# A change to a kernel

A Trainium2 kernel in Tile. Each change is traced through the code before it is run; then its result is given, and at the end why.

## The inputs

From the reference program:

~~~python
kernel_name = 'mk_adj_resnorm_d2_adj_256_4917a7'
_drawn_inputs = setup_inputs
def setup_inputs(seed: int = 0):
    np.random.seed(seed)
    _w = jnp.asarray
    def _rec_inputs():
        import jax
        import jax.numpy as jnp
        _gk = jax.random.key(seed)
        x = -0.0002928 + 1 * jax.random.normal(jax.random.fold_in(_gk, 1), (8, 2048, 256), jnp.float32)
        _a = jax.random.bernoulli(jax.random.fold_in(_gk, 2), 0.00390625, (2048, 2048))
        _a = jnp.logical_or(_a, jnp.swapaxes(_a, -1, -2))
        _a = jnp.logical_or(_a, jnp.eye(2048, dtype=bool))
        adj = _a.astype(jnp.int32)
        return x, adj
    x, adj = _rec_inputs()
    def _L0_gnn_setup():
        import jax, jax.numpy as jnp
        import numpy as np
        ALPHA = 0.2
        NEG_INF = -1000000000000.0
        key = jax.random.key(seed)
        k1, k2, k3, k4, k5 = jax.random.split(key, 5)
        B, N, C_in, C_out = (8, 2048, 256, 256)
        inp = jax.random.normal(k1, (B, N, C_in), dtype=jnp.float32)
        adj = jax.random.randint(k2, (N, N), 0, 2, dtype=jnp.int32)
        limit = 1.414 * np.sqrt(6.0 / (C_in + C_out))
        W1 = jax.random.uniform(k3, (C_in, C_out), jnp.float32, -limit, limit)
        W2 = jax.random.uniform(k4, (C_in, C_out), jnp.float32, -limit, limit)
        W3 = jax.random.uniform(k5, (C_in, C_out), jnp.float32, -limit, limit)
        return {'inp': inp, 'adj': adj, 'W1': W1, 'W2': W2, 'W3': W3}
    _L0_gnn_all = _L0_gnn_setup()
    _L0_gnn_in = {k: v for k, v in _L0_gnn_all.items() if k in ('W1', 'W2', 'W3', )}
    del _L0_gnn_all
    def _L1_gnn_setup():
        import jax, jax.numpy as jnp
        import numpy as np
        IN_DIM = 256
        OUT_DIM = 64
        NUM_HEADS = 4
        ALPHA = 0.2
        NEG_INF = -9000000000000000.0
        key = jax.random.key(seed)
        k1, k2, k3, k4 = jax.random.split(key, 4)
        B, N = (4, 2048)
        h = jax.random.normal(k1, (B, N, IN_DIM), dtype=jnp.float32)
        adj = jax.random.randint(k2, (N, N), 0, 2, dtype=jnp.int32)
        W = jax.random.normal(k3, (IN_DIM, NUM_HEADS * OUT_DIM), dtype=jnp.float32) * (1.0 / np.sqrt(IN_DIM))
        a = jax.random.normal(k4, (2 * OUT_DIM,), dtype=jnp.float32) * (1.0 / np.sqrt(2 * OUT_DIM))
        return {'h': h, 'adj': adj, 'W': W, 'a': a}
    _L1_gnn_all = _L1_gnn_setup()
    _L1_gnn_in = {k: v for k, v in _L1_gnn_all.items() if k in ('W', 'a', )}
    del _L1_gnn_all
    return {
        "x": x,
        "adj": adj,
        "L0_gnn_W1": _L0_gnn_in["W1"],
        "L0_gnn_W2": _L0_gnn_in["W2"],
        "L0_gnn_W3": _L0_gnn_in["W3"],
        "L1_gnn_W": _L1_gnn_in["W"],
        "L1_gnn_a": _L1_gnn_in["a"],
    }
def setup_inputs(seed=0):
    import zlib
    import numpy as np
    out = dict(_drawn_inputs(seed))
    spreads = {}
    factors = {}
    for name, (base, spread) in spreads.items():
        noise = np.random.default_rng([zlib.crc32(name.encode()), seed]).standard_normal(out[name].shape)
        drawn = base * np.exp(spread * noise) if base else spread * noise
        out[name] = jnp.asarray(drawn.astype(out[name].dtype))
    for name, factor in factors.items():
        out[name] = (out[name] * factor).astype(out[name].dtype)
    return out
~~~

## The kernel

This version passes the check below. Parts that the changes do not touch are left out, as marked.

~~~python
import math
from collections import deque
from contextlib import ExitStack
from functools import partial
from heapq import heappop, heappush
import concourse.bass as bass
import concourse.tile as tile
from concourse import mybir
from concourse.bass import ts
from concourse.masks import make_identity
from concourse._compat import with_exitstack
F32 = mybir.dt.float32
# ... lines 13 to 18 left out
AX = mybir.AxisListType
PSUM = bass.MemoryType.PSUM
AT = bass.IndirectOffsetOnAxis
P = 128
ALPHA = 0.2
EPS = 1e-5
H = 4
# ... lines 26 to 28 left out
UP = 2.0**60
# ... lines 30 to 32 left out
EXTRA = SLOTS[0] - MAIN
CHUNK = 2
# ... lines 35 to 42 left out
class Weights:
    def __init__(self, nc, const, tmp, ps_tile, w1, w2, w3, wq, a, C, tag, homes=None):
        KC = C // P
        self.ident = const.tile([P, P], F32, tag="ident", name=f"{tag}ident")
# ... lines 47 to 55 left out
        self.sqs = const.tile([P, KC, C + 3 * H], F32, tag="wqs", name=f"{tag}wqs")
# ... lines 57 to 64 left out
        self.of = nc, tmp, ps_tile, C, tag
    def products(self):
        nc, tmp, ps_tile, C, tag = self.of
        w12, a_bc = self.given
        KC = C // P
        wT = tmp.tile([P, 2, KC, C], F32, tag="t", name=f"{tag}wT")
        for i in range(2):
            pt = ps_tile(f"{tag}ps_w{i}")
# ... lines 73 to 90 left out
    def terms(self):
        nc, tmp, ps_tile, C, tag = self.of
        a_bc = self.given[1]
        for k in range(C // P):
            for j in range(2):
# ... lines 96 to 102 left out
                nc.vector.tensor_reduce(
                    self.wqs[:, k, C + (1 - j) * H : C + (2 - j) * H], prod, AX.X, ALU.add
                )
            nc.vector.tensor_copy(self.sqs[:, k, :H], self.wqs[:, k, C + H :])
    def rows_of(self, nc, const, j, C):
        self.wd = const.tile([P, C // P, P], F32, tag="wd", name="wd")
        nc.gpsimd.memset(self.wd, 0.0)
        for k in range(C // P):
            nc.vector.tensor_copy(
                self.wd[:, k, :].rearrange("p (h r) -> p h r", h=H)[:, :, 0],
                self.wqs[:, k, C + (1 - j) * H : C + (2 - j) * H],
            )
@with_exitstack
def fast_path(
    ctx: ExitStack,
# ... lines 118 to 127 left out
):
    nc = tc.nc
    B, N, C = x.shape
    NT = N // P
    KC = C // P
    HB = B // 2
    HC = HB * C
    MOST = 2 + MAIN // 2 + EXTRA
    HG = HB * H
    HW = HC // 2
    CD = C + H
    QW = 2 * CD
    offs = [sum(SLOTS[:t]) for t in range(NT)]
    total = sum(SLOTS)
    const = ctx.enter_context(tc.tile_pool(name="const", bufs=1))
    ring = ctx.enter_context(tc.tile_pool(name="ring", bufs=RING + MORE))
# ... lines 144 to 150 stand in the diff
    def ps_tile(name):
        return ps.tile([P, 512], F32, tag="ps", name=name)
    def acc_tile(name):
        return psa.tile([P, 512], F32, tag="acc", name=name)
    def ring_tile(name):
        return ring.tile([P, CHUNK * 2 * QW], F32, tag="ring", name=name)
    def wide_tile(name):
        return wp.tile([P, 2 * QW], F32, tag="t", name=name)
    def gather(dst, table, index):
        nc.gpsimd.indirect_dma_start(
            out=dst, out_offset=None, in_=table, in_offset=AT(ap=index, axis=0),
            bounds_check=table.shape[0] - 1, oob_is_err=False,
        )
    def scatter(group, table, index, src):
        nc.gpsimd.engine_nop()
        ins = nc.gpsimd.indirect_dma_start(
            out=table, out_offset=AT(ap=index, axis=0), in_=src, in_offset=None
        )
        tc.declare_no_dep(ins.ins, group=group, reason="no row is written twice")
        tc.add_to_no_dep_group(group, ins.ins)
    xg = [tc.dram_tile([N, HC], F32, name=f"xg_{h}") for h in range(2)]
    edges = tc.dram_tile([N, N], I16, name="edges")
    x1s = [tc.dram_tile([N, HC], F32, name=f"x1s_{h}") for h in range(2)]
    qg = [tc.dram_tile([N, 2 * QW], F32, name=f"qg_{h}") for h in range(2)]
    own_d = [tc.dram_tile([N, HG], F32, name=f"own_{h}") for h in range(2)]
    nc.scalar.preload_act_table_set("natural_log_exp_and_others")
    setup = tc.manual_schedule()
# ... lines 178 to 192 stand in the diff
        nc.sync.dma_start(r[:, :N].bitcast(I32), adj[ts(it, P), :])
        adjs.append(r)
    count = xrp.tile([P, N], I16, tag="xr", name="count")
    nc.gpsimd.iota(count, pattern=[[1, N]], base=1, channel_multiplier=0)
    ids = const.tile([P, NT], F32, tag="ids", name="ids")
    nc.gpsimd.iota(
        ids, pattern=[[P, NT]], base=0, channel_multiplier=1, allow_small_or_imprecise_dtypes=True
    )
    one = const.tile([P, 1], F32, tag="one", name="one")
    nc.gpsimd.memset(one, 1.0)
    ones = const.tile([P, P], F32, tag="ones", name="ones")
    nc.gpsimd.memset(ones, 1.0)
    deg = const.tile([P, NT], F32, tag="deg", name="deg")
    junk = hs_rows.bitcast(BF16)[:, :N]
    def numbered(r):
        v = r.bitcast(I16)[:, :N]
        nc.vector.scalar_tensor_tensor(v, r[:, :N].bitcast(I32), 0.0, count, ALU.is_gt, ALU.mult)
        return v
    bits = g_rows.rearrange("p i c -> p (i c)").bitcast(BF16)
    which = bits[:, : NT * P].rearrange("p (t d) -> p t d", t=NT)
    rest = bits[:, NT * P :]
# ... lines 214 to 220 stand in the diff
    )
    nc.vector.tensor_scalar(below, row, ids[:, 0:1], None, ALU.is_gt)
    nc.vector.tensor_scalar(down, row, -1.0, -0.5, ALU.mult, ALU.add)
    nc.gpsimd.memset(all_ones, 1.0)
    nc.gpsimd.memset(halves, 0.5)
    before_it = [acc_tile(f"before_{b}") for b in range(4)]
    def passed(it):
        for b in range(4):
            nc.tensor.matmul(
                before_it[b].rearrange("p (t d) -> p t d", t=4),
                lhsT=halves,
                rhs=above[:, it % 4].unsqueeze(1).to_broadcast([P, 4, P]),
# ... lines 233 to 235 left out
    def counted(it):
# ... lines 237 to 239 left out
        for b in range(4):
            k = min(4 * b + 3 - it, 4)
            if k > 0:
                nc.tensor.matmul(
                    before_it[b][:, (4 - k) * P :].rearrange("p (t d) -> p t d", t=k),
                    lhsT=all_ones,
                    rhs=which[:, it, :].unsqueeze(1).to_broadcast([P, k, P]),
# ... lines 247 to 283 left out
    at = xo_rows[:, NT * (NT + 1) :][:, : NT * NT].rearrange("p (t s) -> p t s", t=NT)
# ... lines 285 to 331 left out
    order = const.tile([P, NT], I32, tag="order", name="order")
# ... lines 333 to 335 left out
    orderP = const.tile([P, NT, 2], I32, tag="orderP", name="orderP")
# ... lines 337 to 344 left out
    for r in range(2):
        rr = slice(64 * r, 64 * r + 64)
        pr = ps_tile(f"ps_half_{r}")[:, :NT]
        for c in range(2):
            nc.tensor.matmul(
# ... lines 350 to 354 left out
                tile_position=(64 * r, 64 * c),
# ... lines 356 to 360 left out
    ctx.enter_context(tc.manual_schedule(engines={mybir.EngineType.Pool}))
# ... lines 362 to 367 left out
        nc.vector.tensor_scalar(listless, neg, 0.0, 0.0, ALU.is_lt, ALU.add, accum_out=found)
# ... lines 369 to 392 left out
    up = list(range(NT))[::-1]
    def root(mv, name):
        _, var = mv
# ... lines 396 to 415 left out
    def due(distance, stage, *args):
        heappush(events, (clock[0] + distance, len(stamps), partial(stage, *args)))
        stamps.append(None)
    def turn(src, name, dst):
        for i in range(2):
            pt = ps_tile(f"ps_t_{name}_{i}")
            for j in range(4):
                nc.tensor.transpose(pt[:, ts(j, P)], src[:, ts(4 * i + j, P)], ident)
            due(2, nc.scalar.copy, dst[:, ts(i, 512)], pt)
    def project(srcT, weight, name, distance, evict):
        for i in range(2):
            pp = ps_tile(f"ps_p_{name}_{i}")
            for j in range(2):
                for k in range(KC):
                    nc.tensor.matmul(
                        pp[:, ts(j, C)],
                        lhsT=srcT[:, ts((2 * i + j) * KC + k, P)],
                        rhs=weight[:, k, :],
                        start=(k == 0),
                        stop=(k == KC - 1),
                    )
            due(distance + i, evict, i, pp)
    class Part:
        def __init__(self, at, K, extra):
            self.at, self.K, self.extra = at, K, extra
            self.main = K - extra
            self.wide = self.main + (EXTRA if extra else 0)
            self.plan = [[at + self.main]] if extra else []
            for k in range(0, self.main, CHUNK):
                self.plan.append([at + i for i in range(k, min(k + CHUNK, self.main))])
# ... lines 446 to 448 left out
    class Unit:
        def __init__(self, layer, h, t):
            self.layer, self.h, self.t = layer, h, t
            self.K = SLOTS[t]
            self.name = f"{layer}_{h}_{t}"
# ... lines 454 to 456 left out
            elif layer == 0 and n >= SPLIT:
# ... lines 458 to 460 left out
            self.parts = [Part(0, n, False)]
            if n < self.K:
                self.parts.append(Part(n, self.K - n, t == 0))
            self.chunks = [[] for _ in self.parts]
            self.wx = self.gx = None
            self.placed = False
            self.done = [0] * len(self.parts)
# ... lines 468 to 475 stand in the diff
    clock = [0]
    credits = [RING]
    jobs = deque()
    def chunk_job(u, i, c):
        cols = u.parts[i].plan[c]
        n = len(cols)
        r = ring_tile(f"s_{u.name}_{i}_{c}")
        table = (xg, qg)[u.layer][u.h]
        rows = r[:, : CHUNK * table.shape[1]].rearrange("p (s w) -> p s w", s=CHUNK)
        for i_, k in enumerate(cols):
            o = offs[u.t] + k
            gather(rows[:, i_, :], table[:, :], idx[:, o : o + 1])
        u.chunks[i].append((rows, n, clock[0]))
    def pump():
        while jobs and credits[0] > 0 and jobs[0][0]():
            credits[0] -= 1
            jobs.popleft()[1]()
    listed = [False] * NT
    loaded = {}
    def list_job(t):
        r = ring_tile(f"nb_{t}")
        if t in up[:3]:
            gather(r[:, :N].bitcast(I32), adj, order[:, t : t + 1])
        else:
            gather(r.bitcast(I16)[:, :N], edges[:, :], order[:, t : t + 1])
        loaded[t] = r
    def neighbours(t):
        K, o = SLOTS[t], offs[t]
        while t not in loaded:
            yield
        at = clock[0] + 4
        while clock[0] < at:
            yield
        v = loaded[t].bitcast(I16)[:, :N]
        if t in up[:3]:
            numbered(loaded[t])
        blocks = 16 if K > 19 else 12
        some = sp.tile([P, 128], F32, tag="some", name=f"some_{t}", bufs=1)[:, : 8 * blocks]
# ... lines 514 to 535 left out
        listed[t] = True
        if t == 0:
            yield from extras(m, o)
    one_of, of_one = ones, w.given[1]
# ... lines 540 to 542 left out
    def pause(n):
        at = clock[0] + n
        while clock[0] < at:
            yield
    def extras(m, o):
        b = wide_tile("extras")
        row, lower, from_, F, G = (b[:, i * P : i * P + P] for i in range(5))
        end, far = F[:, 64:65], F[:, 65:66]
        F, G = F[:, : EXTRA + 2], G[:, : EXTRA + 2]
# ... lines 552 to 558 left out
        nc.vector.tensor_scalar(
            G[:, :EXTRA], m[:, MAIN : MAIN + EXTRA], 0.5, 0.0, ALU.is_gt, ALU.add, accum_out=end
# ... lines 561 to 563 left out
        pb = ps_tile("ps_base")
# ... lines 565 to 567 left out
        nc.vector.tensor_tensor(end, end, F[:, 0:1], ALU.add)
        nc.vector.tensor_scalar(bad[:, NT + 3 : NT + 4], end, float(P), None, ALU.is_gt)
        nc.vector.tensor_scalar(from_, row, F[:, 0:1], None, ALU.is_ge)
        nc.vector.scalar_tensor_tensor(one_of, row, end, from_, ALU.is_lt, ALU.mult)
        yield from pause(2)
        pt = ps_tile("ps_extras")
        nc.tensor.transpose(pt[:, :P], one_of, ident)
        nc.tensor.matmul(pt[:, P : P + EXTRA + 2], lhsT=one_of, rhs=F, start=True, stop=True)
        yield from pause(2)
        nc.vector.tensor_copy(of_one, pt[:, :P])
        nc.vector.tensor_copy(G, pt[:, P : P + EXTRA + 2])
        nc.vector.tensor_tensor(end, p, G[:, 0:1], ALU.subtract)
        nc.vector.tensor_scalar(place, row[:, :EXTRA], end, None, ALU.is_equal)
        nc.vector.tensor_scalar(place, place, G[:, 1:2], None, ALU.mult)
        nc.vector.tensor_tensor(F[:, 2:], G[:, 2:], place, ALU.mult)
        nc.vector.tensor_reduce(end, F[:, 2:], AX.X, ALU.add)
        nc.vector.tensor_scalar(far, G[:, 1:2], 0.5, FAR, ALU.is_lt, ALU.mult)
        nc.vector.scalar_tensor_tensor(
            idx[:, o + MAIN : o + MAIN + 1], end, 1.0, far, ALU.subtract, ALU.add
# ... lines 587 to 609 stand in the diff
            yield
        u.g = g_rows[:, u.index % 2, :]
        project(
            xT, w.A, f"g_{u.name}", 2, lambda i, pp: nc.scalar.copy(u.g[:, ts(i, 512)], pp)
        )
        for _ in range(5):
            yield
        u.ready = True
    def dots(u, rows, others, into):
        for b in range(HB):
            jt = sp.tile([P, C], BF16, tag="j", name=f"j_{u.name}_{clock[0]}_{b}", bufs=4)
            nc.vector.tensor_tensor_reduce(
                out=jt,
                in0=rows[:, ts(b, C)],
                in1=others(b),
                scale=1.0,
                scalar=0.0,
                op0=ALU.mult,
                op1=ALU.add,
                accum_out=into(b),
            )
    def logits0(u):
        while not u.ready:
            yield 0
        for i, part in enumerate(u.parts):
            n, o = f"{u.name}_{i}", offs[u.t] + part.at
            K = part.wide
            if i == 0:
                both = ep.tile([P, 2, HB, MOST], F32, tag="e", name=f"e_{n}")
            e = both[:, i, :, : 1 + K + 1]
            if part.extra:
                yield from extra_logits0(u, i, e)
            for k in range(part.main):
                if i == 0 and k == part.main - 4 and u.parts[-1].extra:
                    due(0, spread_g, u)
                c, s = part.where(k)
                while len(u.chunks[i]) <= c:
                    yield 0
                while clock[0] < u.chunks[i][c][2] + 3:
# ... lines 649 to 682 left out
    def extra_logits0(u, i, e):
# ... lines 684 to 686 left out
        while clock[0] < u.chunks[i][0][2] + 3:
# ... lines 688 to 697 left out
        nc.vector.tensor_tensor(
            ex,
            x.unsqueeze(2).to_broadcast([P, HB, EXTRA]),
            place.unsqueeze(1).to_broadcast([P, HB, EXTRA]),
            ALU.mult,
        )
        def to_rows():
            pe = ps_tile(f"ps_xe_{u.name}")[:, : HB * EXTRA]
            nc.tensor.matmul(
                pe, lhsT=of_one, rhs=b[:, 16 : 16 + HB * EXTRA], start=True, stop=True
# ... lines 708 to 716 left out
    def weights0(u, i, K, e, m):
        p = v = e[:, :, 1 : 1 + K]
        sm = sp.tile([P, HG], F32, tag="s1", name=f"s_{u.name}_{i}")[:, :HB]
        if i:
            v = e[:, :, 1 : 2 + K]
            nc.vector.tensor_tensor(e[:, :, 1 + K], e[:, :, 0], u.s[0], ALU.mult)
        nc.vector.tensor_reduce(sm, v, AX.X, ALU.add)
        if i == len(u.parts) - 1:
            nc.vector.reciprocal(sm, sm)
            v = e[:, :, : 1 + K] if i else p
            nc.vector.tensor_tensor(
# ... lines 728 to 734 stand in the diff
        u.p[i] = p
    def extra_weights0(u, p):
        pw = ps_tile(f"ps_xw_{u.name}")[:, : HB * EXTRA].rearrange("p (b k) -> p b k", b=HB)
        nc.tensor.matmul(pw, lhsT=one_of, rhs=p, start=True, stop=True)
        def select():
            b = wide_tile(f"xw_{u.name}")
            x, wx = b[:, 16 : 16 + HB * EXTRA].rearrange("p (b k) -> p b k", b=HB), b[:, :HB]
            nc.vector.tensor_tensor(
                x, pw, place.unsqueeze(1).to_broadcast([P, HB, EXTRA]), ALU.mult
            )
# ... lines 745 to 753 stand in the diff
            for c in range(2):
                nc.tensor.matmul(
                    pf[64 * c : 64 * c + 64],
                    lhsT=ident[rr, rr],
                    rhs=f[rr, ts(c, G)],
                    start=True,
                    stop=True,
                    tile_position=(64 * r, 64 * c),
# ... lines 762 to 801 stand in the diff
                while u.p[i] is None:
                    yield 0
                if u.layer == 1:
# ... lines 805 to 814 stand in the diff
                if part.extra:
# ... lines 816 to 828 stand in the diff
                    yield 1
    def scaled(u, i, part):
        chunks = -(-part.main // CHUNK)
        def rows_of(c):
            rows, n, _ = u.chunks[i][c]
            v = rows[:, :n, :].rearrange("p s (b w) -> p (s b) w", b=HB)
# ... lines 835 to 839 left out
        def by_columns(c, a):
            _, v, pv = operands(c, u.ps[i])
            for g in range(H):
                nc.scalar.activation(
                    v[:, a, g, :], v[:, a, g, :], AF.Copy, scale=pv[:, a, g : g + 1]
                )
        for c in range(chunks):
# ... lines 847 to 850 left out
            if c % SHARE != SHARE - 1:
                nc.vector.tensor_tensor(
                    v, v, pv.unsqueeze(3).to_broadcast([P, n, H, D]), ALU.mult
# ... lines 854 to 856 left out
        if part.extra:
            while u.wx is None:
                yield 0
            n, v = rows_of(0)
            wx = u.wx.rearrange("p (b g) -> p b g", b=HB)
            nc.vector.tensor_tensor(
                v, v, wx.unsqueeze(3).to_broadcast([P, n, H, D]), ALU.mult
            )
# ... lines 865 to 913 stand in the diff
            u.st = sp.tile([P, 2, nc.vector.BN_STATS_DIM], F32, tag="st", name=f"st_{n}")
# ... lines 915 to 921 stand in the diff
            )
            if i == 1:
                mv = u.st.rearrange("p i (b s) -> p (i b) s", s=3)
                u.mv = mv[:, :, 1], mv[:, :, 2]
                rested[u.index] = clock[0]
                due(2, roots)
# ... lines 928 to 934 left out
        def norms(b0):
            for b in (b0, b0 + 1):
                normalise(u.yb, u.yb, b, *u.scales)
            if b0:
                nc.sync.dma_start(x1s[h][ts(t, P), :], u.y)
                due(2, turn_x)
        def turn_x():
            u.x1T = wide_tile(f"x1T_{n}")
            turn(u.y, f"x1_{n}", u.x1T)
# ... lines 944 to 991 stand in the diff
        nc.sync.dma_start(u.own, own_d[h][ts(t, P), :])
        u.ready = True
        yield
    def logits1(u):
        while not u.ready:
            yield 0
        for i, part in enumerate(u.parts):
            n = f"{u.name}_{i}"
            so = u.own.rearrange("p (b g) -> p b g", b=HB)
            e = ep.tile([P, part.wide + 2 * i, HG], F32, tag="e", name=f"e_{n}")
            for c in range(len(part.plan)):
                while len(u.chunks[i]) <= c:
                    yield 0
                while clock[0] < u.chunks[i][c][2] + 5:
                    yield 0
                rows, ns, _ = u.chunks[i][c]
                if part.extra and c == 0:
                    extra_logits1(u, i, e, rows)
                    yield 1
                    continue
                k = i + (c - part.extra) * CHUNK
                nc.vector.tensor_tensor(
                    e[:, k : k + ns, :].rearrange("p s (b g) -> p s b g", b=HB),
                    rows[:, :ns, :].rearrange("p s (b w) -> p s b w", b=HB)[:, :, :, C:],
                    so.unsqueeze(1).to_broadcast([P, ns, HB, H]),
                    ALU.add,
                )
                yield ns
            while part.extra and not u.placed:
# ... lines 1021 to 1023 left out
    def extra_logits1(u, i, e, rows):
        k, wide = i + u.parts[i].main, [P, EXTRA, HG]
        b = wide_tile(f"xe_{u.name}")
        x, ex = b[:, :HG], b[:, HG : HG + EXTRA * HG]
        nc.vector.tensor_copy(
            x.rearrange("p (b g) -> p b g", b=HB),
            rows[:, 0, :].rearrange("p (b w) -> p b w", b=HB)[:, :, C:],
# ... lines 1031 to 1050 left out
    def maxima1(u, i, part, e):
        K = part.wide
# ... lines 1053 to 1068 left out
    def weights1(u, i, part, e):
        K, main = part.wide, part.main
# ... lines 1071 to 1078 left out
        if i == len(u.parts) - 1:
# ... lines 1080 to 1085 left out
            for k in range((SHARE - 1) * CHUNK, main, SHARE * CHUNK):
                own = p[:, k : min(k + CHUNK, main), :]
                normal(own, own)
            if part.extra:
                own = p[:, main:K, :]
                normal(own, own)
                due(1, extra_weights1, u, own)
            if i:
                nc.vector.tensor_tensor(e[:, 0, :], e[:, 0, :], sm, ALU.mult)
                due(2, spread_shares, u, e[:, 0, :])
        else:
            nc.vector.tensor_copy(pw, p)
        u.s.append(sm)
        u.p[i], u.ps[i] = pw, p
    def extra_weights1(u, p):
        pw = ps_tile(f"ps_xw_{u.name}")[:, : EXTRA * HG]
# ... lines 1102 to 1104 left out
        def select():
            b = wide_tile(f"xw_{u.name}")
            x, wx = b[:, HG : HG + EXTRA * HG].rearrange("p (k c) -> p k c", k=EXTRA), b[:, :HG]
            nc.vector.tensor_tensor(
                x,
                pw.rearrange("p (k c) -> p k c", k=EXTRA),
                place.unsqueeze(2).to_broadcast([P, EXTRA, HG]),
                ALU.mult,
            )
            nc.vector.tensor_reduce(wx, x.rearrange("p k c -> p c k"), AX.X, ALU.add)
            u.wx = wx
        due(2, select)
    def share_of_first(u):
        u.v = wide_tile(f"v_{u.name}")[:, :HC]
        for r in range(2):
            nc.vector.tensor_tensor(
                u.v[:, ts(r, HW)].rearrange("p (a d) -> p a d", d=D),
                u.accs[0][r].rearrange("p (a d) -> p a d", d=D),
                u.fs[:, r, :].unsqueeze(2).to_broadcast([P, HG // 2, D]),
                ALU.mult,
# ... lines 1125 to 1131 stand in the diff
            for k in range(part.K):
                while u.done[i] <= (k // CHUNK if k < part.main else -(-part.main // CHUNK)):
                    yield 0
                if acc is None:
                    acc = [acc_tile(f"acc_{u.name}_{i}_{r}") for r in range(2)]
# ... lines 1137 to 1145 stand in the diff
                    share_of_first(u)
                yield 1
            u.accs.append(acc)
    def after1(u):
        h, t, n = u.h, u.t, u.name
        u.xf = u.xr.rearrange("p r c -> p (r c)")
        u.yb = u.xf.rearrange("p (b c) -> p b c", b=HB)
        u.st = sp.tile([P, 2, nc.vector.BN_STATS_DIM], F32, tag="st", name=f"st_{n}")
        split = len(u.parts) == 2
        def whole():
            u.r = u.accs[-1]
            if split:
                u.r = [u.v[:, ts(r, HW)] for r in range(2)]
                for r in range(2):
                    nc.vector.tensor_tensor(u.r[r], u.r[r], u.accs[1][r], ALU.add)
        def exponentials():
            u.ex = wide_tile(f"ex_{n}")[:, :HC]
            for r in range(2):
                nc.scalar.activation(u.ex[:, ts(r, HW)], u.r[r], AF.Exp)
        def below():
            nc.scalar.activation(u.ex, u.ex, AF.Relu, bias=one, scale=-1.0)
        def less():
            nc.vector.tensor_tensor(u.xf, u.xf, u.ex, ALU.subtract)
        def above(r):
            nc.vector.scalar_tensor_tensor(
                u.xr[:, r, :], u.r[r], 0.0, u.xr[:, r, :], ALU.max, ALU.add
# ... lines 1172 to 1202 left out
        at = 4 if split else 2
        due(2, whole)
        due(at, exponentials)
        due(at + 1, below)
        due(at + 4, less)
        due(at + 5, above, 0)
        due(at + 6, above, 1)
    units = [Unit(0, h, t) for h in range(2) for t in up]
    mixed = up[:8] + up[15:] + up[8:15]
    units += [Unit(1, 0, t) for t in mixed] + [Unit(1, 1, t) for t in mixed[::-1]]
    for j, u in enumerate(units):
        if j == 0:
            for t in up[:3]:
                jobs.append((lambda: True, lambda t=t: list_job(t)))
        elif j + 2 < NT:
            t = up[j + 2]
            jobs.append((lambda: True, lambda t=t: list_job(t)))
        for i, part in enumerate(u.parts):
            for c in range(len(part.plan)):
                jobs.append(
                    (
                        lambda u=u, x=part.extra and c == 0: listed[u.t]
                        and (u.layer == 0 or tabled[0] >= NT * (u.h + 1))
# ... lines 1226 to 1229 left out
    for j, u in enumerate(units):
        u.index = j
    before = (before0, before1)
    logits = (logits0, logits1)
    sums = (sums0, sums1)
    ahead, opened, owned, rested = [0.0], [0], [0], {}
    def all_logits():
        for u in units:
            yield from logits[u.layer](u)
            scored[0] += 1
    stream = all_logits()
    drawing, drawn = weighted(), [0]
    queues = [deque() for _ in range(3)]
# ... lines 1243 to 1250 stand in the diff
        while late and late[0][0] <= clock[0]:
            late.popleft()[1]()
        while events and events[0][0] <= clock[0]:
            heappop(events)[2]()
        if drawn[0] < AHEAD:
            drawn[0] += next(drawing, 0)
        for _ in range(2):
            if ahead[0] < limit:
                ahead[0] += next(stream, 0)
        for queue in queues:
            for _ in range(min(len(queue), 2)):
                if queue and next(queue[0], queue) is queue:
                    queue.popleft()
        clock[0] += 1
# ... lines 1265 to 1270 left out
    for t in up[:3]:
        lists.append(neighbours(t))
    for u in units[:3]:
        starts.append(before[u.layer](u))
    for j, u in enumerate(units):
        begun = False
        if 0 < j and j + 2 < NT:
            lists.append(neighbours(up[j + 2]))
        if j == NT:
            ends.append(checks())
        ends_of = [u.K - part.at - part.K for part in u.parts]
        follow = [part.K for part in u.parts[1:] + units[min(j + 1, len(units) - 1)].parts[:1]]
        while len(ends) > 1:
            tick(0)
        if 2 <= j < 10:
            b, i = divmod(j - 2, 2)
            n = ts(i, N // 2)
            nc.gpsimd.dma_start(xg[1][n, ts(b, C)], x[HB + b, n])
        opened[0] = j
        left = float(u.K)
        for share in sums[u.layer](u):
# ... lines 1292 to 1316 left out
):
    nc = tc.nc
    B, N, C = x.shape
    NT = N // P
    KC = C // P
    NCH = N // 512
    const = ctx.enter_context(tc.tile_pool(name="gconst", bufs=1))
# ... lines 1324 to 1329 left out
    ep = ctx.enter_context(tc.tile_pool(name="gepi", bufs=2))
    sp = ctx.enter_context(tc.tile_pool(name="gsmall", bufs=8))
    ps = ctx.enter_context(tc.tile_pool(name="gps", bufs=3, space=PSUM))
    psa = ctx.enter_context(tc.tile_pool(name="gpsa", bufs=2, space=PSUM))
    def ps_tile(name):
        return ps.tile([P, 1024], F32, tag="ps", name=name)
# ... lines 1336 to 1340 left out
    ident = w.ident
# ... lines 1342 to 1346 left out
    def batch(b):
# ... lines 1348 to 1352 left out
        def transpose_rows(dst, name):
            for g in range(NT // 4):
                pt = ps_tile(f"gps_x_{name}_{g}").rearrange("p (k n) -> p k n", k=KC)
# ... lines 1356 to 1362 left out
        def transpose_p(t, name):
            pT = ptp.tile([P, NT, P], F32, tag="pT", name=f"gpT_{name}")
            for half in range(2):
                pt = ps_tile(f"gps_t_{name}_{half}").rearrange("p (j n) -> p j n", n=P)
# ... lines 1367 to 1370 left out
        def masked_max(t, it, name):
            mx = sp.tile([P, 1], F32, tag="mx", name=f"gmx_{name}")
            nc.vector.tensor_tensor_reduce(
# ... lines 1374 to 1376 left out
                scale=UP,
# ... lines 1378 to 1394 left out
        xT = [wide_tile(f"gxT_{k}") for k in range(KC)]
# ... lines 1396 to 1423 left out
        for it in range(NT):
# ... lines 1425 to 1442 left out
            acc = psa.tile([P, 512], F32, tag="acc", name=f"gacc0_{it}")[:, :C]
            for j in range(NT):
                nc.tensor.matmul(
                    acc, lhsT=pT[:, j, :], rhs=h3[:, j, :], start=(j == 0), stop=(j == NT - 1)
# ... lines 1447 to 1454 left out
        xT = [wide_tile(f"gx1T_{k}") for k in range(KC)]
# ... lines 1456 to 1471 left out
        for g in range(NT // 2):
            pq = ps_tile(f"gps_q_{g}").rearrange("p (j d) -> p j d", j=2)
# ... lines 1474 to 1492 left out
        for it in range(NT):
            sm = sp.tile([P, H], F32, tag="sm1", name=f"gsm1_{it}")
            acc = psa.tile([P, 512], F32, tag="acc", name=f"gacc1_{it}")[:, :C]
# ... lines 1496 to 1553 left out
def kernel(**inputs):
# ... lines 1555 to 1561 left out
    for name in _INS:
        v = _np.ascontiguousarray(inputs[name])
        arrays[f"in_{name}_dram"] = v
        args.append(
            nc.dram_tensor(
# ... lines 1567 to 1570 left out
    args.append(nc.dram_tensor("out_0_dram", shape, F32, kind="ExternalOutput").ap())
# ... lines 1572 to 1575 left out
~~~

## The check

Each version is built for the chip and then run in the instruction-level simulator with its race detector on. The run must end, and the outputs must be finite and agree with the reference within bounds. A version can fail by a data race, a semaphore race, a deadlock, NaN or inf, wrong values, a read of memory that it has not written, or a refusal by the build. The simulator fills memory that was never written with NaN and refuses most reads of bytes that still belong to an earlier tile. Tile gives a tile its slot at its first write; tiles of one tag take their slots in the order in which the code first writes them, while other ready work may be reordered; a deadlock over slots is found when the kernel is built. The race detector takes semaphore waits and drains, with what follows from them, as order. Queue order serves between TensorE's matmuls and transposes, except in the row-tile case below; on another engine it does not order a compute instruction's write after an earlier compute instruction's read, whatever the distance. It also counts as data races, when nothing orders them, two engines on one PSUM bank and 32-partition quadrant, reads included; two matmuls from different row tiles of one tiling mode into one bank and quadrant; and two Pool instructions in which different Q7 cores both read or both write the same 16 partitions, the cores being counted from each operand's start partition. A wait on an engine's compute instruction covers its earlier compute instructions. Most reads of SBUF or PSUM bytes last written under another tensor's name are refused, padding included.

## Change 1, to the kernel above

~~~diff
--- before.py
+++ after.py
@@ -144,7 +144,7 @@
     xrp = ctx.enter_context(tc.tile_pool(name="xres", bufs=4))
     wp = ctx.enter_context(tc.tile_pool(name="wide", bufs=4))
     ep = ctx.enter_context(tc.tile_pool(name="e", bufs=3))
-    dp = ctx.enter_context(tc.tile_pool(name="diag", bufs=4))
+    dp = ctx.enter_context(tc.tile_pool(name="diag", bufs=8))
     sp = ctx.enter_context(tc.tile_pool(name="small", bufs=4))
     ps = ctx.enter_context(tc.tile_pool(name="ps", bufs=4, space=PSUM))
     psa = ctx.enter_context(tc.tile_pool(name="psa", bufs=4, space=PSUM))
@@ -178,15 +178,18 @@
     setup.__enter__()
     held = [ring_tile(f"held_{i}") for i in range(MORE)]
     kept = held[2][:, : 2 * KC * C].rearrange("p (i k c) -> p i k c", i=2, k=KC)
-    q_rows = held[2][:, 2 * KC * C :][:, : 2 * (QW + 2 * H)].rearrange("p (r w) -> p r w", r=2)
+    q_rows = held[2][:, 2 * KC * C :][:, : 2 * QW + 4 * H]
     w = Weights(nc, const, wp, ps_tile, w1, w2, w3, wq, a, C, "", (kept[:, 0], kept[:, 1]))
     ident = w.ident
     g_rows = held[0][:, : 2 * HC].rearrange("p (i c) -> p i c", i=2)
     xo_rows, hs_rows = held[1][:, :HC], held[1][:, HC : 2 * HC]
     for r in held[:2]:
         nc.gpsimd.memset(r[:, 2 * HC :], 0.0)
-    twice = const.tile([P, 64], F32, tag="twice", name="twice")
-    nc.vector.tensor_tensor(twice, ident[:, :64], ident[:, 64:], ALU.add)
+    four = const.tile([P, 64], F32, tag="four", name="four")
+    nc.vector.tensor_tensor(four, ident[:, :64], ident[:, 64:], ALU.add)
+    nc.vector.tensor_tensor(four[:, :32], four[:, :32], four[:, 32:], ALU.add)
+    four, within = four[:, :32], four[:, 32:36]
+    nc.vector.tensor_reduce(within, ident.rearrange("p (r n) -> p r n", r=4), AX.X, ALU.add)
     adjs = []
     for it in range(NT):
         r = ring_tile(f"adj_{it}")
@@ -214,7 +217,7 @@
     below, all_ones, halves = (rest[:, ts(i, P)] for i in range(3))
     above = rest[:, 3 * P : 7 * P].rearrange("p (i d) -> p i d", i=4)
     homes = rest[:, 7 * P :][:, : 3 * NT * NT].rearrange("p (t f s) -> p t f s", t=NT, f=3)
-    spare = q_rows.rearrange("p r w -> p (r w)")
+    spare = q_rows
     row, down = (spare[:, ts(i, P)] for i in range(2))
     nc.gpsimd.iota(
         row, pattern=[[1, P]], base=0, channel_multiplier=0, allow_small_or_imprecise_dtypes=True
@@ -468,8 +471,8 @@
             self.p = [None] * len(self.parts)
             self.ps = [None] * len(self.parts)
             self.m, self.s, self.diags = [], [], []
-            self.xo = None
-            self.ready = self.turned = False
+            self.xr = self.fs = None
+            self.ready = False
     scored, tabled = [0], [0]
     late = deque()
     events, stamps = [], []
@@ -587,23 +590,18 @@
         )
         numbered_extras[0] = True
     def own_rows(u):
-        u.xo = xo_rows
-        gather(u.xo, xg[u.h][:, :], order[:, u.t : u.t + 1])
+        if u.index % 5 == 3:
+            u.xr = xo_rows
+        else:
+            u.xr = xrp.tile([P, HC], F32, tag="xr", name=f"xr_{u.name}")
+        gather(u.xr, xg[u.h][:, :], order[:, u.t : u.t + 1])
     def before0(u):
-        while u.xo is None:
+        while u.xr is None:
             yield
-        xo = u.xo
-        u.xr = xrp.tile([P, 2, HW], F32, tag="xr", name=f"xr_{u.name}")
-        for r in range(2):
-            for c in range(2):
-                nc.sync.dma_start(
-                    u.xr[64 * c : 64 * c + 64, r, :], xo[64 * r : 64 * r + 64, ts(c, HW)]
-                )
         for _ in range(4):
             yield
         xT = wide_tile(f"xT_{u.name}")
-        turn(xo, f"x_{u.name}", xT)
-        u.turned = True
+        turn(u.xr, f"x_{u.name}", xT)
         for _ in range(4):
             yield
         while scored[0] < u.index - 1:
@@ -728,7 +726,14 @@
                 v, v, sm.unsqueeze(2).to_broadcast([P, HB, v.shape[2]]), ALU.mult
             )
             if i:
-                due(2, spread_shares, u, e[:, :, 0])
+                f = sp.tile([P, HB, 4], F32, tag="f0", name=f"f_{u.name}", bufs=1)
+                nc.vector.tensor_tensor(
+                    f,
+                    e[:, :, 0].unsqueeze(2).to_broadcast([P, HB, 4]),
+                    within.unsqueeze(1).to_broadcast([P, HB, 4]),
+                    ALU.mult,
+                )
+                due(1, shares0, u, f)
             if u.parts[i].extra:
                 due(2, extra_weights0, u, p[:, :, K - EXTRA :])
         u.s.append(sm)
@@ -745,9 +750,25 @@
             nc.vector.tensor_reduce(wx, x, AX.X, ALU.add)
             u.wx = wx
         due(2, select)
+    def shares0(u, f):
+        pf = ps_tile(f"ps_f_{u.name}")[:, :4]
+        for b in range(HB):
+            nc.tensor.matmul(
+                pf[32 * b : 32 * b + 32],
+                lhsT=four,
+                rhs=f[:, b, :],
+                start=True,
+                stop=True,
+                tile_position=(0, 32 * b),
+            )
+        def out():
+            fs = sp.tile([P, 4], F32, tag="fs0", name=f"fs_{u.name}", bufs=2)
+            nc.scalar.copy(fs, pf)
+            u.fs = fs
+        due(2, out)
     def spread_shares(u, f):
-        G = 2 if u.layer == 0 else HG // 2
-        fs = sp.tile([P, 2, G], F32, tag=f"f{u.layer}", name=f"f_{u.name}", bufs=2 - u.layer)
+        G = HG // 2
+        fs = sp.tile([P, 2, G], F32, tag="f1", name=f"f_{u.name}", bufs=1)
         for r in range(2):
             rr = slice(64 * r, 64 * r + 64)
             pf = ps_tile(f"ps_f_{u.name}_{r}")[:, :G]
@@ -762,40 +783,52 @@
                 )
             due(2, nc.scalar.copy, fs[:, r, :], pf)
         u.fs = fs
-    def add_slot(acc, k, K, rows, diag):
-        for j in range(1 if diag is None else 2):
+    def add_slot0(acc, rows, diag, first, last):
+        for b in range(HB):
+            for r in range(4):
+                rr = slice(32 * r, 32 * r + 32)
+                nc.tensor.matmul(
+                    acc[r][32 * b : 32 * b + 32, :C],
+                    lhsT=diag[rr, b, :],
+                    rhs=rows[rr, ts(b, C)],
+                    start=first,
+                    stop=last,
+                    tile_position=(32 * r, 32 * b),
+                )
+    def add_slot(acc, k, K, rows):
+        for c in range(2):
+            for r in range(2):
+                rr = slice(64 * r, 64 * r + 64)
+                nc.tensor.matmul(
+                    acc[r][64 * c : 64 * c + 64, :],
+                    lhsT=ident[rr, rr],
+                    rhs=rows[rr, ts(c, 2 * CD)].rearrange("p (j w) -> p j w", j=2)[:, :, :C],
+                    start=(k == 0),
+                    stop=(k == K - 1),
+                    tile_position=(64 * r, 64 * c),
+                )
+    def add_extra0(acc, rows, diags):
+        for r in range(4):
+            for b in range(HB):
+                nc.tensor.matmul(
+                    acc[r][32 * b : 32 * b + 32, :C],
+                    lhsT=diags[r][:, b, :],
+                    rhs=rows[:, ts(b, C)],
+                    start=False,
+                    stop=False,
+                    tile_position=(0, 32 * b),
+                )
+    def add_extra(acc, rows):
+        for r in range(2):
             for c in range(2):
-                for r in range(2):
-                    rr = slice(64 * r, 64 * r + 64)
-                    if diag is None:
-                        out, lhsT = acc[r][64 * c : 64 * c + 64, :], ident[rr, rr]
-                        rhs = rows[rr, ts(c, 2 * CD)].rearrange("p (j w) -> p j w", j=2)[:, :, :C]
-                    else:
-                        out, lhsT = acc[r][64 * c : 64 * c + 64, ts(j, C)], diag[rr, 2 * c + j, :]
-                        rhs = rows[rr, ts(2 * c + j, C)]
-                    nc.tensor.matmul(
-                        out,
-                        lhsT=lhsT,
-                        rhs=rhs,
-                        start=(k == 0 and j == 0),
-                        stop=(k == K - 1 and (j == 1 or diag is None)),
-                        tile_position=(64 * r, 64 * c),
-                    )
-    def add_extra(acc, rows, lhsT, width):
-        for r in range(2):
-            for j in range(2 * C // width):
-                for c in range(2):
-                    rhs = rows[:, ts(2 * c + j, C)]
-                    if width > C:
-                        rhs = rows[:, ts(c, 2 * CD)].rearrange("p (j w) -> p j w", j=2)[:, :, :C]
-                    nc.tensor.matmul(
-                        acc[r][64 * c : 64 * c + 64, ts(j, width)],
-                        lhsT=lhsT(r, c, j),
-                        rhs=rhs,
-                        start=False,
-                        stop=(j == 2 * C // width - 1),
-                        tile_position=(0, 64 * c),
-                    )
+                nc.tensor.matmul(
+                    acc[r][64 * c : 64 * c + 64, :],
+                    lhsT=of_one[:, ts(r, 64)],
+                    rhs=rows[:, ts(c, 2 * CD)].rearrange("p (j w) -> p j w", j=2)[:, :, :C],
+                    start=False,
+                    stop=True,
+                    tile_position=(0, 64 * c),
+                )
     def weighted():
         for u in units:
             for i, part in enumerate(u.parts):
@@ -805,10 +838,10 @@
                     yield from scaled(u, i, part)
                     continue
                 for k in range(part.main):
-                    diag = dp.tile([P, HB, 64], F32, tag="dg", name=f"dg_{u.name}_{i}_{k}")
+                    diag = dp.tile([P, HB, 32], F32, tag="dg", name=f"dg_{u.name}_{i}_{k}")
                     for b in range(HB):
                         nc.scalar.activation(
-                            diag[:, b, :], twice, AF.Copy, scale=u.p[i][:, b, k : k + 1]
+                            diag[:, b, :], four, AF.Copy, scale=u.p[i][:, b, k : k + 1]
                         )
                     u.diags.append(diag)
                     yield 1
@@ -816,13 +849,13 @@
                     while u.wx is None:
                         yield 0
                     both = []
-                    for r in range(2):
+                    for r in range(4):
                         both.append(
-                            dp.tile([P, HB, 64], F32, tag="dg", name=f"dg_{u.name}_x_{r}")
+                            dp.tile([P, HB, 32], F32, tag="dg", name=f"dg_{u.name}_x_{r}")
                         )
                         for b in range(HB):
                             nc.scalar.activation(
-                                both[r][:, b, :], of_one[:, ts(r, 64)], AF.Copy,
+                                both[r][:, b, :], of_one[:, ts(r, 32)], AF.Copy,
                                 scale=u.wx[:, b : b + 1],
                             )
                     u.diags.append(both)
@@ -865,49 +898,53 @@
             u.done[i] = chunks + 1
             yield 1
     def sums0(u):
-        u.accs = []
+        u.hs = hs_rows
         for i, part in enumerate(u.parts):
             acc = None
             for k in range(part.K):
                 while len(u.diags) <= part.at + k:
                     yield 0
                 if acc is None:
-                    acc = [acc_tile(f"acc_{u.name}_{i}_{r}") for r in range(2)]
+                    acc = [acc_tile(f"acc_{u.name}_{i}_{r}") for r in range(4)]
                 diag = u.diags[part.at + k]
                 c, s = part.where(k) if k < part.main else (0, 0)
                 rows, n, _ = u.chunks[i][c]
                 if k < part.main:
-                    add_slot(acc, k, part.K, rows[:, s, :], diag)
+                    add_slot0(acc, rows[:, s, :], diag, k == 0, i == 0 and k == part.K - 1)
                 else:
-                    add_extra(
-                        acc, rows[:, 0, :], lambda r, c, j: diag[r][:, 2 * c + j, :], C
-                    )
+                    add_extra0(acc, rows[:, 0, :], diag)
                 if s == n - 1:
                     credits[0] += 1
-                if i == 1 and k == 4:
-                    u.hs = hs_rows
-                    for r in range(2):
-                        for j in range(2):
-                            nc.scalar.activation(
-                                u.hs[:, ts(2 * r + j, C)], u.accs[0][r][:, ts(j, C)], AF.Copy,
-                                scale=u.fs[:, r, j : j + 1],
+                if k == part.K - 1:
+                    last = i == len(u.parts) - 1
+                    for r in range(4 * i):
+                        nc.tensor.matmul(
+                            acc[r][:, :C], lhsT=ident, rhs=u.hs[:, ts(r, C)], start=False, stop=True
+                        )
+                    while not last and u.fs is None:
+                        yield 0
+                    for r in range(4):
+                        v = u.hs[:, ts(r, C)]
+                        if last:
+                            due(0, nc.scalar.copy, v, acc[r][:, :C])
+                        else:
+                            due(
+                                0, partial(nc.scalar.activation, scale=u.fs[:, r : r + 1]),
+                                v, acc[r][:, :C], AF.Copy,
                             )
                 yield 1
-            u.accs.append(acc)
     def after0(u):
         h, t, n = u.h, u.t, u.name
-        def whole():
-            if len(u.parts) == 2:
-                for r in range(2):
-                    v = u.hs[:, ts(r, HW)]
-                    nc.vector.tensor_tensor(v, v, u.accs[1][r], ALU.add)
-            else:
-                u.hs = hs_rows
-                for r in range(2):
-                    nc.scalar.copy(u.hs[:, ts(r, HW)], u.accs[0][r])
         def turn_h():
             u.hT = wide_tile(f"hT_{n}")
-            turn(u.hs, f"h_{n}", u.hT)
+            by_node = u.hT[:, :HC].rearrange("p (b k r n) -> p k r b n", b=HB, k=KC, r=4)
+            for k in range(KC):
+                pt = ps_tile(f"ps_t_h_{n}_{k}")
+                for r in range(4):
+                    nc.tensor.transpose(
+                        pt[:, ts(r, P)], u.hs[:, r * C + k * P : r * C + k * P + P], ident
+                    )
+                due(2, nc.scalar.copy, by_node[:, k], pt.rearrange("p (r b n) -> p r b n", r=4, b=HB))
         def project_h():
             u.y = wide_tile(f"y0_{n}")[:, :HC]
             u.yb = u.y.rearrange("p (b c) -> p b c", b=HB)
@@ -915,7 +952,7 @@
             project(u.hT, w.w3, f"h_{n}", 3, residual)
         def residual(i, pp):
             nc.vector.scalar_tensor_tensor(
-                u.y[:, ts(i, 512)], pp, 0.0, u.xr[:, i, :], ALU.max, ALU.add
+                u.y[:, ts(i, 512)], pp, 0.0, u.xr[:, ts(i, 512)], ALU.max, ALU.add
             )
             nc.vector.bn_stats(
                 u.st[:, i, :], u.yb[:, 2 * i : 2 * i + 2, :].rearrange("p b c -> p c b")
@@ -944,48 +981,39 @@
             due(4, queries, 0)
             due(6, queries, 1)
         def queries(r):
-            if r == 0:
-                u.qrow = q_rows
-            for j in range(2):
-                i = 2 * r + j
-                pq = ps_tile(f"ps_q_{n}_{i}")
+            u.qrow = q_rows
+            for b in range(2 * r, 2 * r + 2):
+                pq = ps_tile(f"ps_q_{n}_{b}")
                 for k in range(KC):
                     nc.tensor.matmul(
-                        pq[:, : C + 2 * H],
-                        lhsT=u.x1T[:, ts(i * KC + k, P)],
-                        rhs=w.sqs[:, k, j * H : j * H + CD + H],
+                        pq[:, : CD + H],
+                        lhsT=u.x1T[:, ts(b * KC + k, P)],
+                        rhs=w.sqs[:, k, : CD + H] if b == 0 else w.sqs[:, k, H:],
                         start=(k == 0),
                         stop=(k == KC - 1),
                     )
-                due(
-                    2, nc.scalar.copy, u.qrow[:, r, ts(j, CD + H)], pq[:, : CD + H]
-                )
+                if b in (0, HB - 1):
+                    o = 0 if b == 0 else H + b * CD
+                    due(2, nc.scalar.copy, u.qrow[:, o : o + CD + H], pq[:, : CD + H])
+                    continue
+                o = 2 * H + HB * CD + (b - 1) * H
+                due(2, nc.scalar.copy, u.qrow[:, H + b * CD :][:, :CD], pq[:, :CD])
+                due(2, nc.scalar.copy, u.qrow[:, o : o + H], pq[:, CD : CD + H])
             if r == 1:
                 due(3, own_terms)
         def own_terms():
-            for c in range(2):
-                for j in range(2):
-                    nc.sync.dma_start(
-                        own_d[h][ts(t, P), ts(2 * c + j, H)].rearrange("(r p) g -> p r g", r=2),
-                        u.qrow[64 * c : 64 * c + 64, :, j * (QW + H) : j * (QW + H) + H],
-                    )
+            own, o = own_d[h][ts(t, P), :], H + HB * CD
+            nc.sync.dma_start(own[:, :H], u.qrow[:, :H])
+            nc.sync.dma_start(own[:, H : HG - H], u.qrow[:, o + H :])
+            nc.sync.dma_start(own[:, HG - H :], u.qrow[:, o : o + H])
             late.append((clock[0] + 1, store))
         def store():
-            for r in range(2):
-                scatter(
-                    f"q{h}",
-                    qg[h].rearrange("n (q c) -> (n q) c", q=2),
-                    orderP[:, t, r : r + 1],
-                    u.qrow[:, r, H : H + QW],
-                )
+            scatter(f"q{h}", qg[h][:, :], order[:, t : t + 1], u.qrow[:, H : H + HB * CD])
             tabled[0] += 1
             if tabled[0] == 2 * NT:
                 credits[0] += MORE
-        split = len(u.parts) == 2
-        at = 4 if split else 2
-        due(at, whole)
-        due(at + 2, turn_h)
-        due(at + 6, project_h)
+        due(1, turn_h)
+        due(5, project_h)
     def before1(u):
         h, t = u.h, u.t
         u.own = sp.tile([P, HG], F32, tag="own", name=f"own_{u.name}")
@@ -1125,7 +1153,12 @@
             )
     def sums1(u):
         u.xr = xrp.tile([P, 2, HW], F32, tag="xr", name=f"xr_{u.name}")
-        nc.sync.dma_start(u.xr.rearrange("p r c -> p (r c)"), x1s[u.h][ts(u.t, P), :])
+        for r in range(2):
+            for c in range(2):
+                nc.sync.dma_start(
+                    u.xr[64 * c : 64 * c + 64, r, :],
+                    x1s[u.h][u.t * P + 64 * r : u.t * P + 64 * r + 64, ts(c, HW)],
+                )
         u.accs = []
         for i, part in enumerate(u.parts):
             acc = None
@@ -1137,9 +1170,9 @@
                 c, s = part.where(k) if k < part.main else (0, 0)
                 rows, n, _ = u.chunks[i][c]
                 if k < part.main:
-                    add_slot(acc, k, part.K, rows[:, s, :], None)
+                    add_slot(acc, k, part.K, rows[:, s, :])
                 else:
-                    add_extra(acc, rows[:, 0, :], lambda r, c, j: of_one[:, ts(r, 64)], 2 * C)
+                    add_extra(acc, rows[:, 0, :])
                 if s == n - 1:
                     credits[0] += 1
                 if i == 1 and k == 4:
@@ -1243,8 +1276,9 @@
     starts, ends, lists = queues
     def tick(limit):
         m = owned[0]
-        free = m < 5 or m - 5 in rested and clock[0] >= rested[m - 5] + 4
-        if m < min(opened[0] + 4, 2 * NT) and free and (m == 0 or units[m - 1].turned):
+        free = m < 4 or m == 4 and listed[up[2]]
+        free = free or m - 5 in rested and clock[0] >= rested[m - 5] + 4
+        if m < min(opened[0] + 4, 2 * NT) and free:
             own_rows(units[m])
             owned[0] += 1
         pump()
~~~

### Trace

1. The hunks in order.
   - The pool "diag" goes from 4 to 8 buffers.
   - `q_rows` becomes flat, and `twice` becomes `four` plus `within`. `spare` follows `q_rows`.
   - Unit fields: `xo` and `turned` go; `xr` and `fs` come.
   - `own_rows` gathers straight into an "xr" tile, or into `xo_rows` for index % 5 == 3. The four re-layout DMAs go.
   - `weights0` makes `f` (tag f0), and `shares0` makes `fs` (tag fs0) through one ps bank.
   - `spread_shares` is for layer 1 only.
   - `add_slot0` uses 32-row and 32-column tiles and `add_extra0` full-height, 32-column ones, into four acc banks; the layer 1 forms are split off.
   - Diagonals become [P, HB, 32].
   - `sums0` evicts into `hs_rows` and adds the first part back with an `ident` matmul.
   - `after0` has a new `turn_h`, residual slice, queries, own terms and one scatter.
   - `sums1` loads `x1s` permuted. `tick` has a new gate.

2. Constants. `ident[:, :64] + ident[:, 64:]` gives 1 where p % 64 = n. Adding columns 32..63 onto 0..31 gives 1 where p % 32 = n. The tuple assignment evaluates both slices of the old 64-wide tile first, so `within` is columns 32..36. It is overwritten only after the add has read those columns, an access Tile tracks. `within[p, r]` is 1 where p // 32 = r. Both have a writer under their own tile name.

3. Space. A diagonal tile was 4·64·4 = 1024 bytes, times 4; it is now 512, times 8. Both give 4096. `q_rows`: QW = 520, so 2·520 + 16 = 1056 columns, and the ring tile of 2080 less 1024 leaves 1056. The small tiles grow by tens of bytes.

4. `add_slot0`. For b = 0, r = 0 the operands are rows 0..31 and the output is `acc[0][0:32, :256]`, position (0, 0). For b = 3, r = 3 they are rows 96..127 into `acc[3][96:128]`, position (96, 96). Positions match start partitions. Do two row tiles share a bank? `acc[r]` is a whole bank per r, so each bank sees one row tile. Each bank and quadrant gets one `start` at k = 0, so no `first_mm` clears a neighbour's bits. The value is row 32r+n of batch b at `acc[r][32b+n]`.

5. Extras. `both[r]` holds `of_one[:, 32r:32r+32]` times `wx`. Contracting 128 rows gives node 32r+n in `acc[r]` at quadrant b, the same place as the slots. Then `ident` adds `hs` with `start=False`. Could the 128-row matmul count as another row tile in that bank? The check names row tiles of one tiling mode; a full-height tile is another mode. The layer 1 `add_extra` at (0, 64c) already follows (64r, 64c) into the same banks. The Trainium skill's PSUM page says MATMUL writes land in issue order.

6. Shares. `f[p, b, r] = e[p, b, 0]·(p//32 == r)`, so `pf[32b+n, r]` is the share of node 32r+n in batch b. `fs[:, r:r+1]` therefore scales `acc[r]` partition by partition. The four outputs use four quadrants, and `fs` is written before `u.fs` is set.

7. Can the wait on `u.fs` hang? It needs part 1's weights. The old loop needed them as well, because part 1's first diagonal waits for `u.p[1]`. The last chunk's credit is returned before `while not last and u.fs is None`, so gathers are not starved.

8. Acc slots: four tiles per part and four buffers. Part 1 needs part 0's banks. `due(0, ...)` queues the evictions before `yield 1`, and part 1's `start` comes after it. The evictions take their data from earlier matmuls and from `fs`, both written before part 1's `start`, so a cycle is not likely. Part 1 reads `hs` at its last slot and then overwrites it from the banks; PE reads before ACT writes, through the dependence on `acc`.

9. Is `hs` overwritten by the next unit too soon? `turn_h` is due one tick after `after0`, while the next eviction comes after a whole part of slots. Tile tracks the remaining write after read. All four 256-column blocks and 128 partitions of `hs` are written.

10. `turn_h`. The transpose of `hs[:, r*C + k*P ...]` gives [channel, (b n)] in block r, and `by_node[:, k]` takes p, r, b, n into columns (b k r n). `project` reads block (2i+j)·2+k: batch b, half k, nodes 32r+n in order. The pattern has three free dimensions. The evictions are at +2 and `project_h` is at +4 from `turn_h`. The output has nodes on partitions, so `u.xr[:, ts(i, 512)]` matches batches 2i and 2i+1.

11. Slots of "xr". `count` takes one and indices 0, 1, 2 take three; index 3 uses `xo_rows`. Index 4 needs `count` gone. Can Pool block on a read not yet issued? `m == 4 and listed[up[2]]` holds it until the third list is done, the last `numbered` use shown. Index 5 needs index 0 rested, index 8 needs index 3 rested and reuses `xo_rows`, and index 9 needs 4. The gate m - 5 fits each. `rested` is set in `residual` at i == 1, the last printed read of a layer 0 `xr`.

12. Queries. With the printed offsets, `sqs` is own terms, then C + H, then own terms again: C + 3H columns. b = 0 takes :C+2H into columns 0..264. b = 3 takes H: into 4 + 780 = 784..1048, ending in own terms at 1044. b = 1 and 2 place own terms at 1048 and 1052, ending at 1056. `own` columns 0..4, 4..12 and 12..16 read 0..4, 1048..1056 and 1044..1048. The widths agree. The scatter writes 1040 columns, the row of `qg`, by `order`, which matches partition = node.

13. `x1s` now holds node-major rows. `sums1` loads rows 64r.. and columns of half c into `xr[64c.., r]`, the layout layer 1's `acc[r][64c..]` keeps. `own_d` is also node-major, as the layer 1 logits read it. The next unit's copies into `q_rows` wait on the scatter and on the DMAs through tracked accesses.

14. `fs0` has two buffers. A third unit's share before the first's eviction would need its gathers far ahead of the ring credits. AHEAD is left out, but eight diagonal slots double the old count, matching the extras' rise from two to four tiles. Unseen uses of `twice` or `turned` cannot be excluded.

15. Weighing. No printed line gives a fault. The riskiest access is the `ident` accumulation into banks filled by 32-row tiles; it is closed by the full-height tile being another mode and by in-order matmul writes. The next is the Pool gather into `count`'s slot, closed by `listed[up[2]]`. The forecast is that the version passes.

Verdict before the run: it passes the check (chance of passing: 79 in 100).

### Result

The version passed the check. It also gave the right result on a Trainium2 chip.

## Why change 1 passed

A near version deadlocked:

~~~text
DeadlockException: Deadlock detected!
Tile xr_0_0_12_546 (needed by I-549, InstDMACopy from kernel.py::160) is waiting for a slot of tag 'xr' of pool 'xres' (bufs=4); all of that tag's slots are held by count_159, xr_0_0_13_531, xr_0_0_14_527, xr_0_0_15_515.
If the tiles on a line above must be live at the same time, raise bufs= for their tag or give some of them another tag.
  line 1605, in kernel: with _tile.TileContext(nc) as tc:
~~~

From that version to this one:

~~~diff
--- before.py
+++ after.py
@@ -591,5 +591,5 @@
         numbered_extras[0] = True
     def own_rows(u):
-        if u.index % 5 == 4:
+        if u.index % 5 == 3:
             u.xr = xo_rows
         else:
@@ -1277,5 +1277,6 @@
     def tick(limit):
         m = owned[0]
-        free = m < 5 or m - 5 in rested and clock[0] >= rested[m - 5] + 4
+        free = m < 4 or m == 4 and listed[up[2]]
+        free = free or m - 5 in rested and clock[0] >= rested[m - 5] + 4
         if m < min(opened[0] + 4, 2 * NT) and free:
             own_rows(units[m])
~~~

The place most easily broken is the 'xr' tag of pool 'xres', `bufs=4`. `count` takes one slot and is read by every `numbered` call, the last printed one being in `neighbours` for `up[2]`. Indices 0, 1, 2 (t = 15, 14, 13) take the other three.

In the near version index 3 (t = 12) also wanted a slot, since only `u.index % 5 == 4` went to `xo_rows`, and `m < 5` let it be gathered at once. The message shows this: xr_0_0_12 waits at the gather, with count, xr_0_0_13, xr_0_0_14 and xr_0_0_15 holding all four.

The message does not give the cycle's other side. Likely it is Pool: `manual_schedule(engines={mybir.EngineType.Pool})` keeps its written order, so the waiting gather stands ahead of the first unit's chunk gathers, which wait for `listed` and lead to the work that releases xr_0_0_15. What still holds `count` at that point is not settled by the printed lines: the list gathers for `up[:3]` head the `jobs` queue and are taken by the first ticks, but their `numbered` calls are written at least four ticks later.

Here `u.index % 5 == 3` sends index 3 to `xo_rows`, and `m == 4 and listed[up[2]]` holds back index 4 until the third list is written. The `lists` queue runs its generators one after another, so the first two are done too. From m = 5 on, `m - 5 in rested` asks for the unit whose place is reused. The slot rule comes from the check's account of Tile and the message.

The trace in hindsight. The forecast was right. Step 11 decided it: it counted `count` plus indices 0, 1, 2 as the four slots and tied index 4 to `listed[up[2]]`, the lines the near version lacked. Step 15 ranked the `ident` accumulation first; the pass, in the simulator and on the chip, settles that doubt for these inputs. Step 14 rested on a guess about `AHEAD` and on unseen uses of `twice` and `turned`; the build and run show no such fault.

To carry over. When a gather on an engine with a fixed order gets its destination from a rotating tag, count every live holder, set-up tiles included, and check that the code delays the gather until the reads that free its slot have been written.
